# A change to a kernel

A Trainium2 kernel in raw Bass. Each change is traced through the code before it is run; then its result is given, and at the end why.

## The inputs

From the reference program:

~~~python
kernel_name = 'mk_decoder_preln_d4_seqx_r8_b6c9bd'
~~~

The reference program's inputs, by name, type and shape:

~~~text
x: float32 [16, 64, 256]
ctx_512: float32 [16, 64, 64]
L0_attn_Wq: float32 [192, 256]
L0_attn_Wk: float32 [192, 256]
L0_attn_Wv: float32 [384, 256]
L0_attn_Wb: float32 [6, 256]
L0_attn_Wa: float32 [6, 256]
L0_attn_A_log: float32 [6]
L0_attn_dt_bias: float32 [6]
L0_attn_conv_wq: float32 [192, 4]
L0_attn_conv_wk: float32 [192, 4]
L0_attn_conv_wv: float32 [384, 4]
L0_attn_Wg: float32 [384, 256]
L0_attn_norm_w: float32 [64]
L0_attn_Wo: float32 [256, 384]
L0_ffn_gate_w: float32 [256, 8]
L0_ffn_fc1_w: float32 [8, 256, 256]
L0_ffn_fc1_b: float32 [8, 256]
L0_ffn_fc2_w: float32 [8, 256, 256]
L0_ffn_fc2_b: float32 [8, 256]
L0_ffn_alpha: float32 [8]
L1_attn_Wa: float32 [64, 256]
L1_attn_ba: float32 [64]
L1_attn_Wb: float32 [64, 256]
L1_attn_bb: float32 [64]
L1_attn_Wout: float32 [256, 64]
L1_attn_bout: float32 [256]
L1_xattn_Wq: float32 [2048, 256]
L1_xattn_w_kc_q: float32 [16, 128, 192]
L1_xattn_w_kc_kv: float32 [16, 128, 64]
L1_xattn_W_qr: float32 [16, 192, 64]
L1_xattn_W_kr: float32 [16, 64, 64]
L1_xattn_Wo: float32 [256, 2048]
L1_ffn_Wg: float32 [8, 256, 256]
L1_ffn_Wu: float32 [8, 256, 256]
L1_ffn_Wd: float32 [8, 256, 256]
L1_ffn_Ga: float32 [2, 256, 64]
L1_ffn_Gb: float32 [2, 64, 256]
L1_ffn_Ua: float32 [2, 256, 64]
L1_ffn_Ub: float32 [2, 64, 256]
L1_ffn_Da: float32 [2, 256, 64]
L1_ffn_Db: float32 [2, 64, 256]
L1_ffn_Wr: float32 [256, 8]
L1_ffn_temperature: float32 [1]
L2_attn_Wq: float32 [16, 256, 16]
L2_attn_bq: float32 [16, 16]
L2_attn_Wk: float32 [16, 256, 16]
L2_attn_bk: float32 [16, 16]
L2_attn_Wv: float32 [16, 256, 16]
L2_attn_bv: float32 [16, 16]
L2_attn_Wo: float32 [256, 256]
L2_attn_bo: float32 [256]
L2_xattn_Wq: float32 [2048, 256]
L2_xattn_w_kc_q: float32 [16, 128, 192]
L2_xattn_w_kc_kv: float32 [16, 128, 64]
L2_xattn_W_qr: float32 [16, 192, 64]
L2_xattn_W_kr: float32 [16, 64, 64]
L2_xattn_Wo: float32 [256, 2048]
L2_ffn_weight: float32 [256, 256]
L2_ffn_scale: float32 [256]
L2_ffn_expert_masks: float32 [32, 256, 256]
L2_ffn_router_w: float32 [32, 256]
L3_attn_Wq_a: float32 [256, 192]
L3_attn_q_norm_w: float32 [192]
L3_attn_Wq_b: float32 [192, 3072]
L3_attn_Wk_rope: float32 [256, 64]
L3_attn_Wkv_a: float32 [256, 64]
L3_attn_kv_norm_w: float32 [64]
L3_attn_Wkv_b: float32 [64, 4096]
L3_attn_Wo: float32 [2048, 256]
L3_ffn_A: float32 [8, 64, 256]
L3_ffn_Bw: float32 [8, 256, 64]
L3_ffn_Wg: float32 [8, 256]
~~~

## The kernel

This version passes the check below. Parts that the changes do not touch are left out, as marked.

~~~python
from contextlib import ExitStack, contextmanager
import concourse.bass as bass
from concourse import mybir
P = 128
BATCH, SEQ, D = 16, 64, 256
TOK = BATCH * SEQ
NT = TOK // P
KC = D // P
BANK = 512
EPS_LN = 1e-5
ALU = mybir.AluOpType
ACT = mybir.ActivationFunctionType
# ... lines 13 to 23 left out
    def take(self, *dims, rows=P, dt=F32):
        n = 1
        for d in dims:
            n *= d
        words = (n + 1) // 2 if dt == BF16 else n
        assert self.at + words <= self.cols, (self.at, words, self.cols)
        ap = self.tensor[0:rows, self.at:self.at + words]
        self.at += words
        if dt not in (F32, F32R):
            ap = ap.bitcast(dt)
        if len(dims) > 1:
            names = "abcde"[:len(dims)]
            ap = ap.rearrange("p (" + " ".join(names) + ") -> p " + " ".join(names),
                              **{c: d for c, d in zip(names[1:], dims[1:])})
        return ap
# ... lines 39 to 55 left out
        self.eng, self.sem, self.n = eng, sem, 0
# ... lines 57 to 65 left out
def bc(ap, dim, n):
    lst = [list(p) for p in ap.ap]
    lst.insert(dim, [0, n])
    return bass.AP(tensor=ap.tensor, offset=ap.offset, ap=lst)
# ... lines 70 to 92 left out
def layernorm(k, eps=EPS_LN):
    nc, x, h, hT, ps = k.nc, k.x, k.h, k.hT, k.ps
    stats, mv, std, rstd = k.nstats, k.nmv, k.nstd, k.nrstd
# ... lines 96 to 146 left out
def norm_scale(k, s, act, i, grouped=False):
    nc = k.nc
    act.wait_ge(s["n_shift"], i + 1)
    for j in (2 * i, 2 * i + 1):
        to, of = k.h[:, j, :], k.x[:, j, :]
        if grouped:
            to = to.rearrange("p (g n d) -> p n g d", g=GQA_G, d=GQA_D)
            of = of.rearrange("p (n g d) -> p n g d", g=GQA_G, d=GQA_D)
        nc.scalar.activation(to, of, ACT.Identity, bias=k.nshift[:, j:j + 1],
                             scale=k.nrstd[:, j:j + 1]).then_inc(s["n_normed"], 1)
# ... lines 157 to 182 left out
    d, eng = k.dram, k.nc.sync
# ... lines 184 to 194 left out
GQA_KV, GQA_G, GQA_D = 8, 4, 8
def load_gqa(k, w, sem):
    d, eng = k.dram, k.nc.sync
# ... lines 198 to 200 left out
    for half in range(2):
# ... lines 202 to 206 left out
    for half in range(2):
# ... lines 208 to 210 left out
def stage_gqa(k, w):
    nc, ps, x = k.nc, k.ps, k.x
# ... lines 213 to 222 left out
    scale = float(GQA_D) ** -0.5
# ... lines 224 to 226 left out
    def lift(eng, copy, s, j, half):
        eng.wait_ge(s["topped"], j + 1)
        copy(qa[lows[half], j % 3, :, :, :].rearrange("p b g q -> p b (g q)"), bc(ps[lows[half], 6, 0:D], 1, 2)).then_inc(s["lifted"], 1)
# ... lines 230 to 235 left out
    with k.stage("masked", "minus", "keyed", "vzero", "vones", "vals", "asked", "queried", "scored", "maxed", "topped", "lifted",
# ... lines 237 to 324 left out
        def _(pool):
# ... lines 326 to 329 left out
            pool.wait_ge(w.sem, w.loaded)
# ... lines 331 to 343 left out
        def _(act):
# ... lines 345 to 350 left out
            def exps(j, b):
# ... lines 352 to 354 left out
                nc.scalar.activation(pT[:, b, :, :].rearrange("p m q -> p (m q)"),
                                     ps[:, 2 + 2 * b:4 + 2 * b, :].rearrange("p a q -> p (a q)"), ACT.Exp,
                                     scale=scale).then_inc(s["expd"], 1)
            query(0)
            for t in range(NT + 1):
# ... lines 360 to 367 left out
                if t == 0:
                    act.wait_ge(w.sem, w.loaded)
                    act.wait_ge(s["vzero"], 1)
                    for g in range(2):
                        r = slice(64 * g, 64 * g + 64)
                        nc.scalar.copy(vb[r, :, :, g, 0:8], w.vt[r, :, :].rearrange("p b (m n d) -> p b m n d", n=2, d=8)[:, :, :, g, :]).then_inc(s["vals"], 1)
# ... lines 374 to 384 left out
        def _(dve):
# ... lines 386 to 403 left out
            dve.wait_ge(w.sem, w.loaded)
            nc.vector.tensor_tensor(mask, bc(w.gmask[:, 0:4], 1, 2), bc(w.gmask[:, 4:8], 1, 2), ALU.add).then_inc(s["masked"], 1)
            dve.wait_ge(s["masked"], 1)
            for rows in (slice(32, 64), slice(96, 128)):
                nc.vector.tensor_copy(mask[rows, :, :].rearrange("p b n -> p (b n)"), k.ident[rows, rows.start:rows.start + 8]).then_inc(s["masked"], 1)
# ... lines 409 to 424 left out
NH, DH = 16, 64
# ... lines 426 to 439 left out
def attend(k, block, s, t, key_rows, q_of, q_hooks, scale, causal=None, turn_banks=(2, 3), turned=True, lag=2):
    nc, ps, x = k.nc, k.ps, k.x
    @block.tensor
    def _(pe):
        def scores(h):
# ... lines 445 to 451 left out
            for b in range(BATCH):
                tok, at = b * SEQ, (b // 2) * SEQ
                last = nc.tensor.matmul(ps[64 * (b % 2):64 * (b % 2) + 64, 4 + hh, at:at + SEQ],
                                        q_of(h)[:, tok:tok + SEQ], t.kk[r0:r1, tok:tok + SEQ],
                                        start=causal is None, stop=True, skip_group_check=causal is not None,
                                        tile_position=(r0, 64 * (b % 2)))
# ... lines 458 to 506 left out
    def _(act):
        def copy_context(u, hh):
            act.wait_ge(s["pv"], u + 1)
            for jj in range(2):
                dst = t.ctxT[64 * hh:64 * hh + 64, u, :].rearrange("p (a j b q) -> p a j b q", j=2, b=2, q=SEQ)[:, :, jj]
                src = ps[64 * jj:64 * jj + 64, 6:8, :].rearrange("p c (a b e q) -> p (c a) b e q", a=2, b=2, e=2)[:, :, :, hh]
                nc.scalar.copy(dst, src).then_inc(s["ctx"], 1)
        for h in range(NH + lag + 5):
# ... lines 515 to 521 left out
            if lag + 2 <= h < NH + lag + 2:
# ... lines 523 to 526 left out
                nc.scalar.copy(t.pT[:, (g // 2) % 2, g % 2, :, :].rearrange("p a b -> p (a b)"), ps[:, turn_banks[g % 2], :]).then_inc(s["copied"], 1)
            if lag <= h < NH + lag:
                g = h - lag
                act.wait_ge(s["centred"], g + 1)
                nc.scalar.activation(t.pr[:, g % 3, :, :], t.pr[:, g % 3, :, :], ACT.Exp, scale=scale).then_inc(s["expd"], 1)
# ... lines 532 to 577 left out
def load_latent_cross(k, w, sem, L):
    d, eng = k.dram, k.nc.sync
# ... lines 580 to 594 left out
    else:
        w.kcq = r.take(NH, 192)
        of = d["const_rope192"]
        for e in range(2):
            eng.dma_start(w.table[64 * e:64 * e + 64, :, 0:2, :], of[0:64]).then_inc(sem, 16)
            for half in range(2):
                rows = slice(64 * half + 32 * e, 64 * half + 32 * e + 32)
                eng.dma_start(w.table[rows, 0, 2, :], of[64:96, 0, half]).then_inc(sem, 16)
                eng.dma_start(w.table[rows, 1, 2, :], of[64:96, 1, 1 - half]).then_inc(sem, 16)
# ... lines 604 to 606 left out
        rows = slice(64 * hh, 64 * hh + 64)
# ... lines 608 to 616 left out
def fold_cross(k, w, t, c1, qf):
    nc, ps = k.nc, k.ps
# ... lines 619 to 621 left out
    with k.stage("czero", "vzero", "vals", "c1", "c1s", "pm", "pms", "qf", "qfs", "rope", "dup", "kkT", "kks") as (block, s):
        @block.tensor
        def _(pe):
            pe.wait_ge(w.sem, w.loaded)
            def first_products(g):
                if g >= 2:
                    pe.wait_ge(s["c1s"], g - 1)
                for p in range(2):
                    for tile, apart, at_row, width, first in ((0, 64, 0, 64, 0), (1, 64, 0, 64, 96), (2, 32, 0, 32, 64), (2, 32, 64, 32, 160)):
                        at = (3 * p + tile) * DH
                        for e in range(2):
                            r, to = slice(64 * e, 64 * e + 64), at_row + apart * e
# ... lines 634 to 636 left out
            def output_products(g):
                if g:
                    pe.wait_ge(s["pms"], g)
                for i in range(4):
                    h = 4 * g + i
                    last = nc.tensor.matmul(ps[64 * (h % 2):64 * (h % 2) + 64, 2, (i // 2) * D:(i // 2 + 1) * D],
                                            w.kckv[:, h, :], w.wo[:, h, :], start=True, stop=True,
                                            tile_position=(0, 64 * (h % 2)))
# ... lines 645 to 670 left out
        def _(act):
            for g in range(4):
# ... lines 673 to 675 left out
                for e in range(2):
                    own = slice(64 * e, 64 * e + 64)
                    made = ps[:, 5 * (g % 2) + e, 0:384].rearrange("p (n a d) -> p n a d", n=2, a=3)
                    nc.scalar.copy(c1[own, 2 * g:2 * g + 2, 0:2, own], made[own, :, 0:2, :])
                    for lower in (32 * e, 64 + 32 * e):
                        ins = nc.scalar.copy(c1[lower:lower + 32, 2 * g:2 * g + 2, 2, own], made[lower:lower + 32, :, 2, :])
                ins.then_inc(s["c1s"], 1)
                act.wait_ge(s["pm"], g + 1)
                nc.scalar.copy(t.pm[:, 2 * g:2 * g + 2, :].rearrange("p a d -> p (a d)"), ps[:, 2, :]).then_inc(s["pms"], 1)
        @block.vector
        def _(dve):
            dve.wait_ge(w.sem, w.loaded)
# ... lines 688 to 701 left out
            for h in range(NH):
                dve.wait_ge(s["qf"], h + 1)
                e = h % 2
                made = ps[:, 3 + e, 0:384].rearrange("p (c q) -> p c q", c=2)
                nc.vector.tensor_copy(qf[:, :, h // 2, 0:2, 64 * e:64 * e + 64], made.rearrange("p c (a q) -> p c a q", a=2)[:, :, :, 0:64])
                nc.vector.tensor_copy(qf[:, :, h // 2, 2, :].rearrange("p c (a e q) -> p c a e q", a=2, e=2)[:, :, :, e],
                                      made.rearrange("p c (a q) -> p c a q", a=2)[:, :, :, 64:96]).then_inc(s["qfs"], 1)
# ... lines 709 to 713 left out
def stage_L1_both(k, w):
    nc, ps = k.nc, k.ps
# ... lines 716 to 726 left out
    S = 64
    turned_in = (6, 7)
    with k.stage("proj", "tanh", "cut", "scan", "out", "hb", "xh", "xs", "vzero", "vals", "c1", "c1s", "c2", "c2s", "nf", "nfs",
                 "pm", "pms", "rope", "kkT", "kks", *NORM_SEMS) as (block, s):
        @block.tensor
        def _(pe):
# ... lines 733 to 774 left out
            def output_products(g):
                if g:
                    pe.wait_ge(s["pms"], g)
                for i in range(4):
                    h = 4 * g + i
                    last = nc.tensor.matmul(ps[64 * (h % 2):64 * (h % 2) + 64, 2, (i // 2) * D:(i // 2 + 1) * D],
                                            w.kckv[:, h, :], w.wo[:, h, :], start=True, stop=True,
                                            tile_position=(0, 64 * (h % 2)))
                last.then_inc(s["pm"], 1)
            pe.wait_ge(w.sem, w.loaded)
# ... lines 785 to 820 left out
        def _(act):
            def copy_first(g):
# ... lines 823 to 826 left out
                for e in range(2):
                    ins = nc.scalar.copy(cv[:, e], ps[0:96, e, 0:256].rearrange("p (a i d) -> p a i d", a=2, i=2))
                ins.then_inc(s["c1s"], 1)
            def copy_output(g):
                act.wait_ge(s["pm"], g + 1)
                nc.scalar.copy(pm[:, 2 * g:2 * g + 2, :].rearrange("p a d -> p (a d)"), ps[:, 2, :]).then_inc(s["pms"], 1)
            def copy_queries(g):
                act.wait_ge(s["nf"], g + 1)
                nc.scalar.copy(nf[:, :, 4 * g:4 * g + 4, :], ps[:, 4:6, :].rearrange("p c (i d) -> p c i d", d=P)[:, :, :, 0:DH]).then_inc(s["nfs"], 1)
            act.wait_ge(w.sem, w.loaded)
            for g, dst in enumerate((a, b)):
# ... lines 838 to 865 left out
        def _(pool):
            nc.gpsimd.memset(kvt, 0.0).then_inc(s["vzero"], 1)
            pool.wait_ge(w.sem, w.loaded)
# ... lines 869 to 872 left out
        def _(dve):
            def copy_second(g):
# ... lines 875 to 877 left out
                nc.vector.tensor_copy(c2[:, g % 2, :, :], ps[:, 3, :].rearrange("p (i d) -> p i d", d=P)[:, :, 0:DH]).then_inc(s["c2s"], 1)
            dve.wait_ge(w.sem, w.loaded)
            cos, sin = bc(w.rope[:, 0, :], 1, 8), w.rope[:, 1, :]
            for e in range(2):
                o, i = slice(32 * e, 32 * e + 32), slice(32 - 32 * e, 64 - 32 * e)
# ... lines 883 to 889 left out
            for jj in range(2):
                rows = slice(64 * jj, 64 * jj + 64)
# ... lines 892 to 918 left out
    qb = w.region.take(2, TOK)
    with k.stage(*CORE_SEMS) as (block, s):
        def pe_q(pe, h):
# ... lines 922 to 924 left out
            for c in range(KC):
                last = nc.tensor.matmul(ps[:, half, :], nf[:, c, 2 * u:2 * u + 2, :].rearrange("p h d -> p (h d)"),
                                        k.hT[:, c, half * BANK:(half + 1) * BANK], start=c == 0, stop=c == KC - 1)
            last.then_inc(s["q_proj"], 1)
        def act_q(act, h):
# ... lines 930 to 933 left out
            nc.scalar.copy(qb[:, u % 2, half * BANK:(half + 1) * BANK], ps[:, half, :]).then_inc(s["q_ready"], 1)
        attend(k, block, s, t, lambda h: (64 * (h % 2), 64 * (h % 2) + 64),
               lambda h: qb[64 * (h % 2):64 * (h % 2) + 64, (h // 2) % 2, :],
               {"pe": pe_q, "act": act_q, "ready": lambda h: 2 * (h // 2) + 2}, 1.0)
def none(*_):
    pass
def stage_L2_xattn(k, w):
    nc, ps = k.nc, k.ps
# ... lines 942 to 944 left out
    kvt = k.work.take(8, 2, DH)
    c1 = k.work.take(NH // 2, 3, P)
    w.region.at = 2 * 3 * SEQ
    kk = w.region.take(TOK)
# ... lines 949 to 952 left out
    qb = w.region.take(2, TOK)
# ... lines 954 to 960 left out
    with k.stage("cosed", "sined", "roped", *CORE_SEMS) as (block, s):
# ... lines 962 to 981 left out
        def dve_q(dve, v):
# ... lines 983 to 992 left out
            for half in range(2):
                there, here = slice(64 - 64 * half, 128 - 64 * half), slice(64 * half, 64 * half + 64)
                nc.vector.tensor_tensor(by_seq(sn[there, 2, :]), by_seq(seen[here, 2, :]),
                                        bc(w.table[here, 1, 2, :], 1, 4), ALU.mult).then_inc(s["sined"], 1)
        def copy_q(act, v):
# ... lines 998 to 1001 left out
            nc.scalar.copy(qb[:, u % 2, part * D:(part + 1) * D], ps[:, 2, 0:D]).then_inc(s["q_ready"], 1)
        def act_q(act, h):
# ... lines 1004 to 1011 left out
        attend(k, block, s, t, lambda h: (64 * (h % 2), 64 * (h % 2) + 64),
               lambda h: qb[64 * (h % 2):64 * (h % 2) + 64, (h // 2) % 2, :],
               {"pe": lambda pe, h: pe_q(pe, 2 * h), "pe_b": lambda pe, h: pe_q(pe, 2 * h + 1),
                "act": act_q, "act_b": lambda act, h: copy_q(act, 2 * h),
                "dve": lambda dve, h: dve_q(dve, 2 * h), "dve_b": lambda dve, h: dve_q(dve, 2 * h + 1), "ready": lambda h: 4 * (h // 2) + 4,
                "pe_last": lambda pe: narrow(pe, 2 * NH - 1), "act_last": lambda act: copy_q(act, 2 * NH - 1)},
# ... lines 1018 to 1024 stand in the diff
    w.qnT = r.take(NH, 192)
# ... lines 1026 to 1039 stand in the diff
    eng.dma_start(w.vT, d[p + "WvT"]).then_inc(sem, 16)
    eng.dma_start(w.wo, d[p + "Wo"].rearrange("(h p) d -> p h d", p=P)).then_inc(sem, 16)
    eng.dma_start(w.rope, d["const_rope64b"]).then_inc(sem, 16)
    of = d["const_rope64T"]
    eng.dma_start(w.ropeT[:, 0, :], of[:, 0, :]).then_inc(sem, 16)
# ... lines 1045 to 1066 stand in the diff
    with k.stage("sorted", "lat", "sq", "mean", "std", "rstd", "qn", "km", "kvn", "kra", "krb") as (block, s):
        @block.tensor
        def _(pe):
            pe.wait_ge(w.sem, w.loaded)
            for j in range(NT):
                for c in range(KC):
                    last = nc.tensor.matmul(ps[:, j, 0:384], k.hT[:, c, j * P:(j + 1) * P], w.all[:, c, :],
                                            start=c == 0, stop=c == KC - 1)
                last.then_inc(s["lat"], 1)
# ... lines 1076 to 1086 stand in the diff
                act.wait_ge(s["lat"], j + 1)
                if j:
                    act.wait_ge(s["sq"], 2 * j)
                nc.scalar.activation(sq, ps[:, j, 0:192], ACT.Square, accum_out=ss[:, 0, j:j + 1]).then_inc(s["sq"], 1)
                act.wait_ge(s["sq"], 2 * j + 1)
# ... lines 1092 to 1097 stand in the diff
            dve.wait_ge(s["sq"], 2 * NT)
            dve.wait_ge(w.sem, w.loaded)
            krv = kr[:, 0:8, :]
            nc.vector.tensor_tensor(km[:, :, 64:128], ps[:, :, 256:320], bc(w.rope[:, 0, :], 1, NT), ALU.mult).then_inc(s["kra"], 1)
            nc.vector.tensor_tensor(krv, ps[:, :, 320:384], bc(w.rope[:, 1, :], 1, NT), ALU.mult).then_inc(s["kra"], 1)
            dve.wait_ge(s["kra"], 2)
            nc.vector.tensor_tensor(km[:, :, 64:128], km[:, :, 64:128], krv, ALU.add).then_inc(s["krb"], 1)
            for g, n in ((0, 192), (1, 64)):
                nc.vector.tensor_scalar(ss[:, g, :], ss[:, g, :], 1.0 / n, EPS, ALU.mult, ALU.add).then_inc(s["mean"], 1)
            dve.wait_ge(s["std"], 1)
# ... lines 1108 to 1114 stand in the diff
    with k.stage("vzero", "t_qn", "t_km", "c_qn", "c_km", "c_lat", "t_kv", "kvs") as (block, s):
        @block.tensor
        def _(pe):
            for g in range(2):
# ... lines 1119 to 1125 stand in the diff
                last.then_inc(s["t_km"], 1)
            hold(k, 6, 10)
            pe.wait_ge(s["c_qn"], 2)
            pe.wait_ge(s["c_lat"], 2)
            for n in range(8):
                last = nc.tensor.transpose(ps[:, 0, n * DH:(n + 1) * DH], lat[:, n * P:(n + 1) * P], k.ident[0:64, 0:64])
            last.then_inc(s["t_kv"], 1)
        @block.gpsimd
        def _(pool):
            nc.gpsimd.memset(kvt, 0.0).then_inc(s["vzero"], 1)
        @block.vector
        def _(dve):
# ... lines 1138 to 1144 stand in the diff
                nc.vector.tensor_copy(kk[:, g * BANK:(g + 1) * BANK], ps[:, 4 + g, :]).then_inc(s["c_km"], 1)
                for jp in range(2):
                    ins = nc.vector.tensor_copy(
                        lat[:, (2 * g + jp) * 256:(2 * g + jp + 1) * 256].rearrange("p (b j t) -> p b j t", b=2, j=2),
                        ps[0:64, 4 + g, jp * 256:(jp + 1) * 256].rearrange("p (j b t) -> p b j t", j=2, b=2))
                ins.then_inc(s["c_lat"], 1)
            dve.wait_ge(s["t_kv"], 1)
            dve.wait_ge(s["vzero"], 1)
            for jj in range(2):
                rows = slice(64 * jj, 64 * jj + 64)
                nc.vector.tensor_copy(kvt[rows, :, jj, :], ps[rows, 0, :].rearrange("p (n d) -> p n d", d=DH)).then_inc(s["kvs"], 1)
    w.region.at = w.mark
    t = Latent(w.region, w.region, kk, kvt, w.pm, Region(k.h.rearrange("p j d -> p (j d)"), NT * D))
    cs = w.region.take(2, BANK)
    by_seq = lambda ap: ap.rearrange("p (b t) -> p b t", t=SEQ)
# ... lines 1160 to 1178 stand in the diff
            if u >= 2:
                act.wait_ge(s["scored"], 2 * u - 2)
            for e in range(2):
                nc.scalar.copy(qb[0:64, 2 * (u % 2) + e, tok], ps[64 * e:64 * e + 64, 1, :]).then_inc(s["q_top"], 1)
        def dve_q(dve, v):
            dve.wait_ge(s["r_proj"], v + 1)
# ... lines 1185 to 1187 left out
            for to, of in ((slice(0, 64), slice(64, 128)), (slice(64, 128), slice(0, 64))):
                nc.vector.tensor_tensor(by_seq(sn[to, v % 2, :]), by_seq(ps[of, 0, :]), bc(w.ropeT[of, 1, :], 1, 8),
                                        ALU.mult).then_inc(s["sined"], 1)
        @block.gpsimd
        def _(pool):
            for v in range(NH):
                u, tok = place(v)
                pool.wait_ge(s["cosed"], v + 1)
                pool.wait_ge(s["sined"], 2 * v + 2)
                pool.wait_ge(s["q_top"], 2 * v + 2)
                for e in range(2):
                    for half in range(2):
                        made = slice(64 * half + 32 * e, 64 * half + 32 * e + 32)
                        last = nc.gpsimd.tensor_tensor(qb[64 + 32 * half:96 + 32 * half, 2 * (u % 2) + e, tok], cs[made, v % 2, :],
# ... lines 1202 to 1208 stand in the diff
        self.mx, self.eq, self.mr = room.take(NT), room.take(NT, E), room.take(NT)
def pick_first(k, chain, vals, f, sel, picked=None):
    nc = k.nc
    E = vals.shape[-1]
# ... lines 1213 to 1241 left out
    d, eng, r = k.dram, k.nc.sync, w.region
# ... lines 1243 to 1253 left out
def stage_L0_ffn(k, w):
    nc, ps, x, E = k.nc, k.ps, k.x, 8
# ... lines 1256 to 1260 left out
    act1 = r.take(2, KC, TOK)
    combT = r.take(TOK, rows=E)
    h_top, h_rest = k.rounded.take(KC, TOK, dt=F32R), k.rounded.take(KC, TOK, dt=F32R)
    w_top, w_rest = k.rounded.take(2, KC, P, dt=F32R), k.rounded.take(2, KC, P, dt=F32R)
    half_weights = lambda q: w.fc1[:, q // 2, :, (q % 2) * P:(q % 2 + 1) * P]
    with k.stage("h_top", "h_rest", "w_top", "w_rest", "logits", "shifted", "exps", "chain", "comb", "combT", "cT", "h1", "gelu", "y", "acc", "bias", "biased",
# ... lines 1267 to 1270 left out
        def _(pe):
            pe.wait_ge(w.sem, w.loaded)
            route_logits(k, pe, w.gate, E, s["logits"])
            for e in range(E + 1):
                if e < E:
                    for m in range(2):
# ... lines 1277 to 1280 left out
                        for half in range(2):
# ... lines 1282 to 1284 left out
                            for c in range(KC):
                                for part, (a, b) in enumerate(((w_top, h_top), (w_top, h_rest), (w_rest, h_top))):
                                    last = nc.tensor.matmul(ps[:, 2 * m + half, :], a[:, q % 2, c, :],
                                                            b[:, c, half * BANK:(half + 1) * BANK],
                                                            start=c == 0 and part == 0, stop=c == KC - 1 and part == 2)
                            last.then_inc(s["h1"], 1)
                if e == 1:
                    pe.wait_ge(s["comb"], 1)
                    for j in range(NT):
                        last = nc.tensor.transpose(ps[0:E, 5 + j // 4, (j % 4) * P:(j % 4 + 1) * P], comb[:, j, :], k.ident)
# ... lines 1295 to 1322 left out
        def round_weights(act, q):
            nc.scalar.copy(w_top[:, q % 2], half_weights(q)).then_inc(s["w_top"], 1)
        @block.scalar
        def _(act):
            for c in range(KC):
                nc.scalar.copy(h_top[:, c, :], k.hT[:, c, :]).then_inc(s["h_top"], 1)
            act.wait_ge(w.sem, w.loaded)
# ... lines 1330 to 1333 left out
            for e in range(E):
                if e >= 2:
                    act.wait_ge(s["y"], 4 * (e - 1))
                for m in range(2):
                    for half in range(2):
                        act.wait_ge(s["h1"], 4 * e + 2 * m + half + 1)
                        nc.scalar.activation(act1[:, e % 2, m, half * BANK:(half + 1) * BANK], ps[:, 2 * m + half, :], ACT.Gelu,
# ... lines 1341 to 1345 left out
        def _(dve):
# ... lines 1347 to 1350 left out
            dve.wait_ge(w.sem, w.loaded)
# ... lines 1352 to 1382 left out
def load_L1_ffn(k, w, sem):
    d, eng, r = k.dram, k.nc.sync, w.region
    w.g, w.u, w.d = r.take(8, KC, D), r.take(8, KC, D), r.take(8, KC, D)
    w.low = [(r.take(2, D, rows=64), r.take(2, D, rows=64)) for _ in range(3)]
# ... lines 1387 to 1390 left out
    for (a, b), n in zip(w.low, "GUD"):
# ... lines 1392 to 1397 left out
def stage_L1_ffn(k, w):
    import math
    nc, ps, x, E = k.nc, k.ps, k.x, 8
# ... lines 1401 to 1412 left out
    with k.stage("h_top", "h_rest", "w_top", "w_rest", "low", "lowed", "logits", "z", "sig", "dist", "expd", "chain", "gu", "silu", "mid", "y", "acc",
# ... lines 1414 to 1417 left out
        def _(pe):
            pe.wait_ge(w.sem, w.loaded)
            route_logits(k, pe, w.router, E, s["logits"])
            def low_rank(part):
# ... lines 1422 to 1424 left out
                last.then_inc(s["low"], 1)
# ... lines 1426 to 1462 left out
        def _(pool):
            for q in range(2 * E):
                pool.wait_ge(s["w_top"], 2 * q + 2)
                for i, t in enumerate(half_weights(q)):
                    nc.gpsimd.tensor_tensor(w_rest[:, q % 2, i], t, w_top[:, q % 2, i], ALU.subtract).then_inc(s["w_rest"], 1)
        def round_weights(act, q):
            if q == 12:
                act.wait_ge(s["lowed"], 6)
            for i, t in enumerate(half_weights(q)):
                nc.scalar.copy(w_top[:, q % 2, i], t).then_inc(s["w_top"], 1)
        @block.scalar
        def _(act):
            for c in range(KC):
                nc.scalar.copy(h_top[:, c, :], k.hT[:, c, :]).then_inc(s["h_top"], 1)
            act.wait_ge(w.sem, w.loaded)
# ... lines 1478 to 1481 left out
            nc.scalar.activation(wt, dist, ACT.Exp, scale=-1.0 / 0.1).then_inc(s["expd"], 1)
            nc.scalar.activation(fb, dist, ACT.Exp, scale=-1.0 / 0.3).then_inc(s["expd"], 1)
# ... lines 1484 to 1492 left out
        def _(dve):
# ... lines 1494 to 1497 left out
            dve.wait_ge(w.sem, w.loaded)
# ... lines 1499 to 1501 left out
            def add_low(part):
                dve.wait_ge(s["low"], part + 1)
# ... lines 1504 to 1534 left out
            def products(e):
                for i in range(4):
# ... lines 1537 to 1540 left out
                    nc.vector.tensor_tensor(mid[:, e % 2, i // 2, (i % 2) * BANK:(i % 2 + 1) * BANK], sil[:, n % 2, :],
# ... lines 1542 to 1563 left out
def load_L2_ffn(k, w, sem):
    d, eng, r = k.dram, k.nc.sync, w.region
    w.mask = r.take(32, KC, D)
    w.wT, w.router, w.scale = k.fixed.take(KC, D), k.fixed.take(KC, 32), k.fixed.take(D)
# ... lines 1568 to 1570 left out
    eng.dma_start(w.scale, row_on_all(d[p + "scale"])).then_inc(sem, 16)
# ... lines 1572 to 1574 left out
BLOCKS = (TOK - 32) // P + 32
def stage_L2_ffn(k, w):
    nc, ps, x, h, E = k.nc, k.ps, k.x, k.h, 32
    MAGIC = 1.5 * 2 ** 23
    GROUP, LOADS, STORES, TURNED, WEIGHTS = 3, 4, 3, 3, 4
# ... lines 1580 to 1586 left out
    before, every = r.take(P, dt=BF16), r.take(P, dt=BF16)
# ... lines 1588 to 1599 left out
    with k.stage("logits", "shifted", "exps", "chain", "ternary", "masked", "order", "sel", "ranks", "spots", "table",
                 "sent", "slots0", "slots1", "slots2", "slots3", "sorted", "sortedT", "y", "ys", "kept0", "kept1", "kept2",
                 *(f"back{j}" for j in range(NT)), "added", "nope", "noped", "pm", "pms", *NORM_SEMS) as (block, s):
        loaded = lambda g: (s[f"slots{g % LOADS}"], 16 * (g // LOADS + 1))
        kept = lambda g: (s[f"kept{g % STORES}"], 16 * (g // STORES + 1))
        @block.tensor
        def _(pe):
            def turn(b):
                g, n = divmod(b, GROUP)
                if n == 0:
                    pe.wait_ge(*loaded(g))
                if b >= 4:
                    pe.wait_ge(s["sortedT"], b - 3)
                for c in range(KC):
                    last = nc.tensor.transpose(ps[:, b % 4, c * P:(c + 1) * P], slots[:, g % LOADS, n, c * P:(c + 1) * P], k.ident)
                last.then_inc(s["sorted"], 1)
# ... lines 1616 to 1620 left out
                for c in range(KC):
                    last = nc.tensor.matmul(ps[:, 4 + b % 4, 0:D], sortedT[:, b % TURNED, c, :], weight[:, b % WEIGHTS, c, :],
                                            start=c == 0, stop=c == KC - 1)
                last.then_inc(s["y"], 1)
            def fold_nope(g):
# ... lines 1626 to 1635 stand in the diff
                    pe.wait_ge(s["pms"], g - 1)
                for i in range(4):
                    at = 4 * g + i
                    last = nc.tensor.matmul(ps[64 * (at % 2):64 * (at % 2) + 64, g % 2, (i // 2) * D:(i // 2 + 1) * D],
                                            k.next.vT[:, at, :], k.next.wo[:, at, :], start=True, stop=True,
                                            tile_position=(0, 64 * (at % 2)))
                last.then_inc(s["pm"], 1)
            pe.wait_ge(w.sem, w.loaded)
# ... lines 1644 to 1653 left out
            pe.wait_ge(k.next.sem, k.next.loaded)
# ... lines 1655 to 1657 left out
            pe.wait_ge(s["noped"], 4)
# ... lines 1659 to 1668 left out
        def _(act):
            act.wait_ge(s["shifted"], 1)
            nc.scalar.activation(pr, pr, ACT.Exp).then_inc(s["exps"], 1)
            def copy_turned(b):
                act.wait_ge(s["sorted"], b + 1)
                if b >= TURNED:
                    act.wait_ge(s["y"], b - TURNED + 1)
# ... lines 1676 to 1683 stand in the diff
            copy_turned(1)
            for b in range(BLOCKS):
                if b + 2 < BLOCKS:
                    copy_turned(b + 2)
                g, n = divmod(b, GROUP)
# ... lines 1689 to 1691 left out
                nc.scalar.copy(ys[:, g % STORES, n, :], ps[:, 4 + b % 4, 0:D]).then_inc(s["ys"], 1)
            norm_scalar_part(k, s, act, (0, 1))
        @block.sync
        def _(sp):
            def load(g):
                sem, _ = loaded(g)
                if g >= LOADS:
                    sp.wait_ge(s["sorted"], GROUP * (g - LOADS + 1))
# ... lines 1700 to 1728 left out
        def _(dve):
# ... lines 1730 to 1736 left out
            dve.wait_ge(w.sem, w.loaded)
# ... lines 1738 to 1740 left out
            nc.vector.tensor_tensor(w.wT, w.wT, bc(w.scale, 1, KC), ALU.mult).then_inc(s["ternary"], 1)
# ... lines 1742 to 1756 left out
            row = slice(0, 1)
# ... lines 1758 to 1778 left out
def load_L3_ffn(k, w, sem):
    d, eng, r = k.dram, k.nc.sync, w.region
    w.a, w.b, w.router = r.take(KC, BANK), r.take(4, D), r.take(KC, 8)
# ... lines 1782 to 1786 left out
def stage_L3_ffn(k, w):
    nc, ps, x, E, R = k.nc, k.ps, k.x, 8, 64
# ... lines 1789 to 1794 left out
    low, lowT = r.take(2, BANK), r.take(2, BANK)
    with k.stage("logits", "shifted", "exps", "chain", "low", "kept", "turned", "copied", "y", "added") as (block, s):
        @block.tensor
        def _(pe):
            pe.wait_ge(w.sem, w.loaded)
            route_logits(k, pe, w.router, E, s["logits"])
            for i in range(NT + 2):
                if i < NT:
# ... lines 1803 to 1806 left out
                    last.then_inc(s["low"], 1)
                if 1 <= i <= NT:
# ... lines 1809 to 1812 left out
                    for q in range(4):
                        last = nc.tensor.transpose(ps[:, 2 + j % 2, q * P:(q + 1) * P], low[:, j % 2, q * P:(q + 1) * P], k.ident)
# ... lines 1815 to 1824 left out
        def _(act):
            act.wait_ge(s["shifted"], 1)
            nc.scalar.activation(pr, pr, ACT.Exp).then_inc(s["exps"], 1)
            for j in range(NT):
# ... lines 1829 to 1831 left out
                nc.scalar.copy(lowT[:, j % 2, :], ps[:, 2 + j % 2, :]).then_inc(s["copied"], 1)
        @block.vector
        def _(dve):
# ... lines 1835 to 1840 left out
            for j in range(NT + 2):
                if j < NT:
                    dve.wait_ge(s["low"], j + 1)
                    if j >= 2:
                        dve.wait_ge(s["turned"], j - 1)
                    nc.vector.tensor_tensor(low[:, j % 2, :].rearrange("p (e r) -> p e r", r=R),
# ... lines 1847 to 1851 left out
    d, eng, r = k.dram, k.nc.sync, w.region
# ... lines 1853 to 1862 left out
def stage_L2_attn(k, w):
    nc, ps, x = k.nc, k.ps, k.x
    k.work.clear()
    r = w.region
    qT, kexp = r.take(KC, TOK), r.take(KC, 2, TOK)
# ... lines 1868 to 1872 left out
    with k.stage("bk", "qk", "copied", "xb") as (block, s):
        @block.tensor
        def _(pe):
            pe.wait_ge(w.sem, w.loaded)
# ... lines 1877 to 1884 left out
        def _(pool):
            pool.wait_ge(w.sem, w.loaded)
            nc.gpsimd.tensor_tensor(x, x, bc(w.bo, 1, NT), ALU.add).then_inc(s["xb"], 1)
        @block.vector
        def _(dve):
            dve.wait_ge(w.sem, w.loaded)
# ... lines 1891 to 1897 left out
        def _(act):
            act.wait_ge(w.sem, w.loaded)
            act.wait_ge(s["bk"], 2)
            for m in range(2):
                act.wait_ge(s["qk"], m + 3)
                for g in range(2):
                    nc.scalar.activation(kexp[:, m, g, :], ps[:, 4 + 2 * m:6 + 2 * m, :].rearrange("p a b -> p (a b)"), ACT.Identity,
                                         bias=bk[:, g, m:m + 1], scale=w.pmask[:, g:g + 1]).then_inc(s["copied"], 1)
    blank = k.work.take(D)
    with k.stage("v", "vzero", "vals", "scored", "maxed", "centred", "expd", "summed", "recip", "probs", "turned", "copied", "pv",
# ... lines 1908 to 1914 left out
        def _(pe):
# ... lines 1916 to 1947 left out
            def weigh(u):
# ... lines 1949 to 1952 left out
                for b in range(BATCH):
                    last = nc.tensor.matmul(ps[32 * i:32 * i + 32, 4 + b // 8, (b % 8) * SEQ:(b % 8 + 1) * SEQ],
                                            vblk[:, b, u, :, :].rearrange("p g d -> p (g d)"),
                                            pT[:, u % 2, b // 2, 64 * (b % 2):64 * (b % 2) + 64], start=True, stop=True,
                                            tile_position=(0, 32 * i))
# ... lines 1958 to 1980 left out
        def copy_turned(act, u):
# ... lines 1982 to 1984 left out
            for n in range(2):
                nc.scalar.copy(pT[:, u % 2, 4 * n:4 * n + 4, :].rearrange("p a b -> p (a b)"), ps[:, 2 + n, :]).then_inc(s["copied"], 1)
# ... lines 1987 to 1991 left out
        def _(act):
            for u in range(8):
                act.wait_ge(s["centred"], u + 1)
                nc.scalar.activation(pr[:, u % 2, :, :], pr[:, u % 2, :, :], ACT.Exp, scale=0.25).then_inc(s["expd"], 1)
# ... lines 1996 to 2004 left out
        def _(dve):
            dve.wait_ge(s["vzero"], 1)
            for n in range(4):
                dve.wait_ge(s["v"], n + 1)
                for g in range(2):
                    rows = slice(64 * g, 64 * g + 64)
                    ins = nc.vector.tensor_copy(vblk[rows, 4 * n:4 * n + 4, :, g, :],
                                                ps[rows, n, :].rearrange("p (b h d) -> p b h d", b=4, d=16))
                ins.then_inc(s["vals"], 1)
# ... lines 2014 to 2046 left out
    d, eng, r = k.dram, k.nc.sync, w.region
# ... lines 2048 to 2052 left out
    w.rows = r.take(2, NH0)
# ... lines 2054 to 2067 left out
    for half in range(2):
# ... lines 2069 to 2073 left out
def stage_L0_attn(k, w):
    nc, ps, x = k.nc, k.ps, k.x
# ... lines 2076 to 2088 left out
    with k.stage("proj", "conv", "silu", "gate", "gated", "ba", "bac") as (block, s):
        @block.tensor
        def _(pe):
            pe.wait_ge(w.sem, w.loaded)
# ... lines 2093 to 2128 left out
        def _(act):
# ... lines 2130 to 2138 left out
            nc.scalar.copy(decay, ba[:, :, 6:12]).then_inc(s["bac"], 1)
# ... lines 2140 to 2142 left out
    with k.stage("z", "az", "e", "ln", "ea", "g", "sq", "ss", "lns", "rinv", "unit", "vT", "vc", "wn") as (block, s):
        @block.tensor
        def _(pe):
            for n in range(4):
# ... lines 2147 to 2152 left out
                last.then_inc(s["ss"], 1)
# ... lines 2154 to 2164 left out
        def _(act):
            act.wait_ge(s["az"], 1)
            nc.scalar.activation(e, az, ACT.Exp, scale=-1.0).then_inc(s["e"], 1)
# ... lines 2168 to 2171 left out
            for n in (0, 2):
                for m in (n, n + 1):
                    act.wait_ge(s["ss"], m + 1)
# ... lines 2175 to 2178 left out
                for m in (n, n + 1):
                    act.wait_ge(s["lns"], m + 1)
                    nc.scalar.activation(rinv[:, m % 2, :], rinv[:, m % 2, :], ACT.Exp, scale=-0.5).then_inc(s["rinv"], 1)
        @block.vector
        def _(dve):
# ... lines 2184 to 2195 left out
            for n in range(4):
                if n + 2 < 4:
                    dve.wait_ge(s["ss"], n + 1)
# ... lines 2199 to 2208 left out
    k.work.at, r.at = mark
# ... lines 2210 to 2228 left out
    with k.stage(*names) as (block, s):
# ... lines 2230 to 2238 left out
        def _(pe):
# ... lines 2240 to 2247 left out
            def products(h, q, bank):
                n, rows = h // 3, slice(32 * (h % 3), 32 * (h % 3) + 32)
                for j in range(NT):
                    for half, own in enumerate(halves):
                        last = nc.tensor.matmul(ps[own, bank, j * SEQ:(j + 1) * SEQ], qk[rows, 2 + n, tokens(j, half)],
                                                qk[rows, q + n, tokens(j, half)], start=True, stop=True,
                                                tile_position=(32 * (h % 3), SEQ * half))
# ... lines 2255 to 2269 left out
            def first(h, l):
# ... lines 2271 to 2297 left out
            def solve(h):
                pe.wait_ge(s["R"], nth(h, 5, 5))
                for j in range(NT):
                    for half, own in enumerate(halves):
                        last = nc.tensor.matmul(ps[own, 3 * (h % 2), j * DV0:(j + 1) * DV0], Rm[h % 4][own, j, :],
                                                vt[own, j, h * DV0:(h + 1) * DV0], start=True, stop=True,
                                                tile_position=(SEQ * half, SEQ * half))
# ... lines 2305 to 2383 left out
        def _(act):
# ... lines 2385 to 2389 left out
            def copy_w(h, l):
# ... lines 2391 to 2393 left out
                nc.scalar.copy(flat(Wm[h % 2]), ps[:, 3 * (h % 2), :]).then_inc(s["Ws"], 1)
            for h in range(2):
                exps(h)
            for pair in range(3):
# ... lines 2398 to 2403 left out
                for h in (a, b):
# ... lines 2405 to 2407 left out
                    nc.scalar.copy(flat(Um[h % 2]), ps[:, 3 * (h % 2), :]).then_inc(s["Us"], 1)
# ... lines 2409 to 2413 left out
        def _(dve):
# ... lines 2415 to 2440 left out
            for own in halves:
                nc.vector.tensor_copy(eye[own, :], k.ident[own, own]).then_inc(s["eye"], 1)
# ... lines 2443 to 2474 left out
    k.work.at = mark[0] + NT * 384
    sq, oT = r.take(NT, 384), k.work.take(NT, 3, P)
    ss, std = k.work.take(NT, NH0), k.work.take(NT, NH0)
    heads = lambda t: t.rearrange("p j (h d) -> p j h d", d=DV0)
    with k.stage("sq", "ss", "eps", "std", "rstd", "on", "og", "turned", "copied", "y", "added",
                 *NORM_SEMS) as (block, s):
        @block.scalar
        def _(act):
            nc.scalar.activation(sq, o_tm, ACT.Square).then_inc(s["sq"], 1)
            act.wait_ge(s["eps"], 1)
            nc.scalar.activation(std, ss, ACT.Sqrt).then_inc(s["std"], 1)
            for j in range(NT):
                act.wait_ge(s["turned"], j + 1)
                nc.scalar.copy(oT[:, j, :, :].rearrange("p a b -> p (a b)"), ps[:, j % 4, 0:384]).then_inc(s["copied"], 1)
# ... lines 2489 to 2505 left out
        def _(dve):
            dve.wait_ge(s["sq"], 1)
            nc.vector.tensor_reduce(ss.rearrange("p j h -> p (j h)"), sq.rearrange("p j (h d) -> p (j h) d", d=DV0), AX.X, ALU.add).then_inc(s["ss"], 1)
            dve.wait_ge(s["ss"], 1)
            nc.vector.tensor_scalar(ss, ss, 1.0 / DV0, 1e-5, ALU.mult, ALU.add).then_inc(s["eps"], 1)
            dve.wait_ge(s["std"], 1)
            nc.vector.reciprocal(ss, std).then_inc(s["rstd"], 1)
# ... lines 2513 to 2553 left out
def decoder(nc, dram, out):
    with ExitStack() as ctx:
# ... lines 2556 to 2558 left out
        arena = ctx.enter_context(nc.sbuf_tensor("fixed", [P, fixed_cols], F32))
        wreg = [ctx.enter_context(nc.sbuf_tensor(f"weights{i}", [P, W_COLS[i]], F32)) for i in range(2)]
        work_cols = total - fixed_cols - sum(W_COLS)
        k.ps = ctx.enter_context(nc.psum_tensor("ps", [P, 8, BANK], F32))
        fixed = Region(arena, fixed_cols)
        k.fixed = fixed
# ... lines 2565 to 2567 left out
        k.ident = fixed.take(P)
# ... lines 2569 to 2694 left out
~~~

## The check

Each version is built for the chip and then run in the instruction-level simulator with its race detector on. The run must end, and the outputs must be finite and agree with the reference within bounds. A version can fail by a data race, a semaphore race, a deadlock, NaN or inf, wrong values, a read of memory that it has not written, or a refusal by the build. The simulator fills memory that was never written with NaN and refuses most reads of bytes that still belong to an earlier tile.

## Change 1, to the kernel above

~~~diff
--- before.py
+++ after.py
@@ -1018,7 +1018,7 @@
                1.0, turn_banks=(3, 3), lag=3)
 def load_L3_attn(k, w, sem):
     d, eng, r = k.dram, k.nc.sync, w.region
-    w.nope = r.take(2, NH // 2, P, rows=96)
+    w.nope, w.low = r.take(NH // 2, P), r.take(NH // 2, P)
     w.pm = r.take(NH // 2, D)
     w.all = r.take(KC, 384)
     w.mark = r.at
@@ -1026,14 +1026,14 @@
     w.kT = r.take(NH, DH)
     w.vT = r.take(NH, DH)
     w.wo = r.take(NH, D)
-    w.rot = r.take(2, NH, DH, rows=96)
+    w.rot, w.rot_low = r.take(NH, DH), r.take(NH, DH, rows=64)
     w.rope = k.fixed.take(2, DH)
     w.ropeT = k.fixed.take(2, SEQ)
-    w.qw = k.fixed.take(2, rows=96)
+    w.qw, w.qw_low = k.fixed.take(3), k.fixed.take(2)
     w.kw = k.fixed.take(DH)
     p = "L3_attn_"
-    for a in range(2):
-        eng.dma_start(w.rot[:, a, :, :], d[p + "Wq_rot"][96 * a:96 * a + 96]).then_inc(sem, 16)
+    eng.dma_start(w.rot, d[p + "Wq_rot"][0:P]).then_inc(sem, 16)
+    eng.dma_start(w.rot_low, d[p + "Wq_rot"][P:192]).then_inc(sem, 16)
     eng.dma_start(w.all, d[p + "Wall"].rearrange("(c p) s -> p c s", p=P)).then_inc(sem, 16)
     eng.dma_start(w.qnT, d[p + "Wq_nopeT"]).then_inc(sem, 16)
     eng.dma_start(w.kT, d[p + "WkT"]).then_inc(sem, 16)
@@ -1045,22 +1045,26 @@
     for n in range(4):
         rows = slice(32, 64) if n < 2 else slice(0, 32)
         eng.dma_start(w.ropeT[32 * n:32 * n + 32, 1, :], of[rows, 1, :]).then_inc(sem, 16)
-    eng.dma_start(w.qw, d[p + "q_norm_w"]).then_inc(sem, 16)
+    of = d[p + "q_norm_w"]
+    eng.dma_start(w.qw[0:96, 1:3], of).then_inc(sem, 16)
+    eng.dma_start(w.qw[96:P, 0:2], of[0:32]).then_inc(sem, 16)
+    for e in range(2):
+        eng.dma_start(w.qw_low[64 * e:64 * e + 64], of[32:96]).then_inc(sem, 16)
     eng.dma_start(w.kw, row_on_all(d[p + "kv_norm_w"])).then_inc(sem, 16)
-    return 16 * 15
+    return 16 * 18
 def stage_L3_attn(k, w):
     nc, ps = k.nc, k.ps
     k.work.clear()
     EPS = 1e-6
     kk = k.work.take(TOK)
     kvt = k.work.take(8, 2, DH)
-    qnT = k.work.take(2, TOK, rows=96)
-    rot = k.work.take(2, NH // 2, P, rows=96)
+    qnT = k.work.take(2, TOK)
+    rot = k.work.take(NH // 2, P)
     ss = k.work.take(2, NT)
     rstd = k.work.take(2, NT)
     qb = k.work.take(4, TOK)
     sn = k.work.take(2, BANK)
-    qn = k.h.rearrange("p j d -> p (j d)")[:, 0:NT * 192].rearrange("p (j d) -> p j d", j=NT)
+    qn = k.h
     km = qb[:, 0, :].rearrange("p (j d) -> p j d", j=NT)
     sq = qb[:, 1, 0:192]
     kr = qb[:, 2, :].rearrange("p (a d) -> p a d", d=DH)
@@ -1076,11 +1080,12 @@
         @block.gpsimd
         def _(pool):
             pool.wait_ge(w.sem, w.loaded)
-            to = rot.rearrange("p a u (n e q) -> p a u n e q", n=2, e=2)
-            of = w.rot.rearrange("p a (u e) (n q) -> p a u e n q", e=2, n=2)
-            for e in range(2):
-                for n in range(2):
-                    nc.gpsimd.tensor_copy(to[:, :, :, n, e, :], of[:, :, :, e, n, :]).then_inc(s["sorted"], 1)
+            for made, loaded in ((rot, w.rot), (w.low[0:64], w.rot_low)):
+                to = made.rearrange("p u (n e q) -> p u n e q", n=2, e=2)
+                of = loaded.rearrange("p (u e) (n q) -> p u e n q", e=2, n=2)
+                for e in range(2):
+                    for n in range(2):
+                        nc.gpsimd.tensor_copy(to[:, :, n, e, :], of[:, :, e, n, :]).then_inc(s["sorted"], 1)
         @block.scalar
         def _(act):
             for j in range(NT):
@@ -1092,6 +1097,10 @@
                 nc.scalar.activation(sq[:, 0:64], ps[:, j, 192:256], ACT.Square, accum_out=ss[:, 1, j:j + 1]).then_inc(s["sq"], 1)
             act.wait_ge(s["mean"], 2)
             nc.scalar.activation(rstd, ss, ACT.Sqrt).then_inc(s["std"], 1)
+            for j in range(NT):
+                act.wait_ge(s["kvn"], j + 1)
+                nc.scalar.activation(qn[:, j, P:D].rearrange("p (e d) -> p e d", e=2), bc(ps[:, j, P:192], 1, 2), ACT.Copy,
+                                     scale=ss[:, 0, j:j + 1]).then_inc(s["qn"], 1)
         @block.vector
         def _(dve):
             dve.wait_ge(s["lat"], NT)
@@ -1108,7 +1117,7 @@
             nc.vector.reciprocal(ss, rstd).then_inc(s["rstd"], 1)
             dve.wait_ge(s["rstd"], 1)
             for j in range(NT):
-                nc.vector.tensor_scalar(qn[:, j, :], ps[:, j, 0:192], ss[:, 0, j:j + 1], None, ALU.mult).then_inc(s["qn"], 1)
+                nc.vector.tensor_scalar(qn[:, j, 0:P], ps[:, j, 0:P], ss[:, 0, j:j + 1], None, ALU.mult).then_inc(s["qn"], 1)
                 nc.vector.scalar_tensor_tensor(km[:, j, 0:64], ps[:, j, 192:256], ss[:, 1, j:j + 1], w.kw,
                                                ALU.mult, ALU.mult).then_inc(s["kvn"], 1)
     lat = qb[0:64, 1, :]
@@ -1119,7 +1128,7 @@
                 for i in range(4):
                     j = 4 * g + i
                     for a in range(2):
-                        last = nc.tensor.transpose(ps[0:96, 2 * g + a, i * P:(i + 1) * P], qn[:, j, 96 * a:96 * a + 96], k.ident)
+                        last = nc.tensor.transpose(ps[:, 2 * g + a, i * P:(i + 1) * P], qn[:, j, a * P:a * P + P], k.ident)
                 last.then_inc(s["t_qn"], 1)
                 for i in range(4):
                     last = nc.tensor.transpose(ps[:, 4 + g, i * P:(i + 1) * P], km[:, 4 * g + i, :], k.ident)
@@ -1138,7 +1147,7 @@
             for g in range(2):
                 dve.wait_ge(s["t_qn"], g + 1)
                 for a in range(2):
-                    ins = nc.vector.tensor_scalar(qnT[:, a, g * BANK:(g + 1) * BANK], ps[0:96, 2 * g + a, :], w.qw[:, a:a + 1], None,
+                    ins = nc.vector.tensor_scalar(qnT[:, a, g * BANK:(g + 1) * BANK], ps[:, 2 * g + a, :], (w.qw, w.qw_low)[a][:, 1:2], None,
                                                   ALU.mult)
                 ins.then_inc(s["c_qn"], 1)
                 dve.wait_ge(s["t_km"], g + 1)
@@ -1160,19 +1169,18 @@
     with k.stage("r_proj", "n_proj", "q_top", "cosed", "sined", *CORE_SEMS) as (block, s):
         def place(v):
             return v // 2, slice((v % 2) * BANK, (v % 2 + 1) * BANK)
-        def projected(pe, v, kind, made):
+        def projected(pe, v):
             u, tok = place(v)
-            for a in range(2):
-                last = nc.tensor.matmul(ps[:, 1 - kind, :], (w.nope, rot)[kind][:, a, u, :], qnT[:, a, tok], start=a == 0, stop=a == 1)
-            last.then_inc(s[made], 1)
-        def rotated_rows(pe, v):
             if v:
                 pe.wait_ge(s["sined"], 2 * v)
-            projected(pe, v, 1, "r_proj")
-        def other_rows(pe, v):
+            nc.tensor.matmul(ps[:, 0, :], rot[:, u, :], qnT[:, 0, tok], start=True, stop=False)
             if v:
                 pe.wait_ge(s["q_top"], 2 * v)
-            projected(pe, v, 0, "n_proj")
+            nc.tensor.matmul(ps[:, 1, :], w.nope[:, u, :], qnT[:, 0, tok], start=True, stop=False)
+            for to, made in ((0, "r_proj"), (1, "n_proj")):
+                rows = slice(64 * to, 64 * to + 64)
+                nc.tensor.matmul(ps[:, to, :], w.low[rows, u, :], qnT[rows, 1, tok], start=False, stop=True,
+                                 tile_position=(64 * to, 0)).then_inc(s[made], 1)
         def act_q(act, v):
             u, tok = place(v)
             act.wait_ge(s["n_proj"], v + 1)
@@ -1202,7 +1210,7 @@
                                                        sn[made, v % 2, :], ALU.add)
                 last.then_inc(s["q_ready"], 1)
         attend(k, block, s, t, lambda h: (0, P), lambda h: qb[:, 2 * ((h // 2) % 2) + h % 2, :],
-               {"pe": rotated_rows, "pe_b": other_rows, "act": none, "act_b": act_q, "dve": dve_q,
+               {"pe": projected, "act": none, "act_b": act_q, "dve": dve_q,
                 "ready": lambda h: 2 * (h // 2) + 2}, 192 ** -0.5, causal=k.causal, turned=False, lag=3)
 class First:
     def __init__(self, room, E):
@@ -1626,10 +1634,10 @@
                 if g >= 2:
                     pe.wait_ge(s["noped"], g - 1)
                 for i in range(4):
-                    for a in range(2):
-                        last = nc.tensor.matmul(ps[0:96, 2 + g % 2, (a * 4 + i) * DH:(a * 4 + i + 1) * DH],
-                                                k.next.qnT[:, 4 * g + i, 96 * a:96 * a + 96], k.next.kT[:, 4 * g + i, :],
-                                                start=True, stop=True)
+                    for a, (first, to) in enumerate(((0, 0), (P, 64))):
+                        last = nc.tensor.matmul(ps[to:P, 2 + g % 2, (a * 4 + i) * DH:(a * 4 + i + 1) * DH],
+                                                k.next.qnT[:, 4 * g + i, first:first + P - to], k.next.kT[:, 4 * g + i, :],
+                                                start=True, stop=True, tile_position=(0, to))
                 last.then_inc(s["nope"], 1)
             def fold_out(g):
                 if g >= 2:
@@ -1676,8 +1684,9 @@
                 nc.scalar.copy(sortedT[:, b % TURNED].rearrange("p c t -> p (c t)"), ps[:, b % 4, 0:KC * P]).then_inc(s["sortedT"], 1)
             for g in range(4):
                 act.wait_ge(s["nope"], g + 1)
-                nc.scalar.copy(k.next.nope[:, :, 2 * g:2 * g + 2, :],
-                               ps[0:96, 2 + g % 2, :].rearrange("p (a i d) -> p a i d", a=2, i=2)).then_inc(s["noped"], 1)
+                for made, rows, half in ((k.next.nope, slice(0, P), 0), (k.next.low, slice(64, P), 1)):
+                    ins = nc.scalar.copy(made[rows, 2 * g:2 * g + 2, :].rearrange("p u d -> p (u d)"), ps[rows, 2 + g % 2, half * D:half * D + D])
+                ins.then_inc(s["noped"], 1)
                 act.wait_ge(s["pm"], g + 1)
                 nc.scalar.copy(k.next.pm[:, 2 * g:2 * g + 2, :].rearrange("p a d -> p (a d)"), ps[:, g % 2, :]).then_inc(s["pms"], 1)
             copy_turned(0)
~~~

### Trace

1. The hunks in order:
 - `load_L3_attn`: `w.nope`/`w.low` and `w.rot`/`w.rot_low` split 192 rows as 128 + 64. `w.qw` becomes 3 columns, `w.qw_low` has 2, and the load count goes from 15 to 18.
 - `stage_L3_attn` buffers: `qnT` on 128 rows, `rot` as `(NH // 2, P)`, `qn = k.h`.
 - Pool sorts `rot` and `w.low[0:64]`, with 8 increments of `sorted`.
 - ACT writes `qn[:, j, P:D]`, DVE writes `qn[:, j, 0:P]`; both increment `qn`.
 - Transposes fill `ps[:, 2g+a]` on all 128 rows, then DVE scales with `(w.qw, w.qw_low)[a][:, 1:2]`.
 - `projected` replaces two hooks, using banks 0 and 1; `pe_b` goes.
 - `fold_nope` and its ACT copy in `stage_L2_ffn` use banks 2 and 3.

2. Sizes. `w.nope` was 2·8·128 = 2048 columns; now there are 1024 + 1024. `w.rot` was 2·16·64 = 2048; now there are 1024 + 1024. `qnT` stays at 2048 and `rot` falls from 2048 to 1024. In `k.fixed`, `w.qw` goes from 2 columns to 3 + 2, growth of 12 bytes per partition. The value of `fixed_cols` is left out, so that total cannot be formed.

3. Load count. The old list is rot 2, all, qnT, kT, vT, wo, rope (8), ropeT top (9), four rotated pieces (13), qw, kw: 15. The new one has rot 2, the same eleven up to 13, qw 1 + 1 + 2 = 17, kw = 18. `return 16 * 18` matches, so `w.loaded` covers every load.

4. Does `qw` hold the right weights? The old operand `[96, 2]` means column a, row p is weight 96a+p. `w.qw[0:96, 1:3] = of` gives column 1 = weight p. `w.qw[96:P, 0:2] = of[0:32]` gives column 1 of row 96+r = weight 96+r. `w.qw_low[64e+r, 1] = of[32+r, 1]` is weight 128+r for both halves. Column 0 of rows 0 to 95 and column 2 of rows 96 to 127 stay unwritten, but only `[:, 1:2]` is read.

5. `fold_nope`. For a=0: lhsT columns 0:128, output rows 0:128, columns i·64. For a=1: `first=128, to=64`, lhsT columns 128:192, output rows 64:128, columns 256+i·64, `tile_position=(0, 64)`. The output start partition matches the column tile. The last write, i=3, a=1, ends at column 512, exactly one bank. Every product is start and stop at once, so cleared bits harm no sum.

6. The copy. `nope` takes `ps[0:128, bank, 0:256]`; `low[64:128]` takes columns 256:512, all written. Heads 4g..4g+3 of 64 columns land as u=2g, 2g+1 of 128. Only the second copy increments `noped`. Can PE reuse the bank while the first copy reads? The Trainium skill's PSUM page gives that queue as strict FIFO, and `noped >= g-1` for g=2 is copy pair 0, of bank 2. Pair 3 is covered by `noped >= 4`. That closes bank reuse.

7. Who writes `w.low`? Rows 64:128 come from the ACT copies in L2. Rows 0:64 come from Pool after `w.loaded`, from `w.rot_low`, 64 rows against 64 rows. `w.low` lies before `w.mark`, so the later `w.region.at = w.mark` does not hand it out. The permutation `[:, :, n, e, :]` from `[:, :, e, n, :]` is the old one with the a dim dropped. The printed streams show no wait on `sorted`.

8. The ACT/DVE split in the latent stage. For j=0 DVE reads bank 0 twice, and `kvn` reaches 1 at the second. ACT waits `kvn >= 1`, then reads bank 0 while DVE is on bank 1. Middle: ACT on 3 after `kvn >= 4`, DVE on 4 or later. Last: `kvn >= 8` equals the total. DVE is FIFO as well, so its earlier read of bank j is over. DVE's whole-bank rope reads precede through `kra` 2. The scale `ss[:, 0, j]` comes from the reciprocal; DVE waited on `rstd` before any `kvn`, so ACT sees it transitively. ACT's earlier read of `ss` into `rstd` precedes DVE's reciprocal by `std`. Output columns 0:128 and 128:256 do not overlap.

9. Is the ACT operand legal? The input is `[p, 2 (step 0), 64]` in PSUM and the output `[p, 2, 64]` in SBUF. A `[P,1]` scale is an operand ACTIVATE takes; whether the builder wants a special form for `ACT.Copy` is not printed, and the Trainium skill lists a per-partition scale without excluding it. Two engines increment `qn`, but no printed wait reads it.

10. Does `qn = k.h` destroy something? All 2048 columns are now overwritten instead of 1536. The stage reads `k.hT` rather than `k.h`, and the core stage already handed out the full `NT * D`. Every column is written: 0:128 by DVE, 128:256 by ACT.

11. Transposed result. `a=1` carries the low 64 latents twice, so `qnT[0:64, 1]` and `qnT[64:128, 1]` hold latents 128:192. Banks 0 to 3 are filled; bank 0 is reused after `c_qn >= 2`.

12. `projected`. Bank 0: `rot` times latents 0:128 (start), then `w.low[0:64]` times `qnT[0:64, 1]`. Bank 1: `w.nope`, then `w.low[64:128]` times `qnT[64:128, 1]` at row tile 64. Operands share their start partitions. The two half-height tiles can overlap, but they write different banks. On bank 1 the full-height product and the 64-row tile share array rows, and matmuls complete in program order. The groups lie in separate banks, so neither start clears the other.

13. Reuse and deadlock. At v, PE waits `sined >= 2v` and `q_top >= 2v`: v=1 needs 2 and 2, v=8 needs 16, v=15 needs 30, each supplied by v-1. `q_top` of v-1 needs `n_proj >= v`, already given, and `scored >= 2u-2` with u=(v-1)//2. For v=5, u=2, that is 2; for v=15, u=7, it is 12. At an earlier hook position, could these scores be unissued? They are for heads up to 2u-3, whose queries finish at v=2u-3 or before. The hook placement in `attend` is left out. `stage_L1_both` passes no `pe_b`, so the key is optional. Nothing printed makes ACT wait for head v before `act_q(v-1)`.

14. Weighing. The arithmetic and layouts agree, and every printed reuse has a wait. The riskiest new access is ACT's read of `ps[:, j, P:192]` beside DVE, closed by `act.wait_ge(s["kvn"], j + 1)`. The remainder is the earlier `q_top` wait in unseen hook order and the 12 bytes in `fixed`. The forecast is a pass.

Verdict before the run: it passes the check (chance of passing: 82 in 100).

### Result

The version passed the check. It also gave the right result on a Trainium2 chip.

## Why change 1 passed

A near version failed with a data race:

~~~text
PsumBankConflict: PSUM bank conflict (core 0): Activation READ(ps) and the earlier DVE READ(ps) both use PSUM bank 0, partitions 0-31, and nothing orders them: the earlier instruction is DVE instruction #1191 and engine Activation is only synchronized with DVE instructions through #1189.
[cut]
~~~

From that version to this one:

~~~diff
--- before.py
+++ after.py
@@ -1098,6 +1098,6 @@
             act.wait_ge(s["mean"], 2)
             nc.scalar.activation(rstd, ss, ACT.Sqrt).then_inc(s["std"], 1)
-            act.wait_ge(s["rstd"], 1)
             for j in range(NT):
+                act.wait_ge(s["kvn"], j + 1)
                 nc.scalar.activation(qn[:, j, P:D].rearrange("p (e d) -> p e d", e=2), bc(ps[:, j, P:192], 1, 2), ACT.Copy,
                                      scale=ss[:, 0, j:j + 1]).then_inc(s["qn"], 1)
~~~

The place most easily broken is the new split of the query scaling between ACT and DVE, since both engines read the same PSUM bank `ps[:, j, ...]`. For each j, DVE reads bank j twice: `tensor_scalar` takes columns 0:128 and `scalar_tensor_tensor` takes 192:256. ACT reads columns 128:192 of that bank. Disjoint columns give no protection: the Trainium skill's PSUM page says that two engines collide on one bank and quadrant, two reads included.

`act.wait_ge(s["kvn"], j + 1)` keeps it right. `kvn` is raised by the second DVE read of bank j, and the VectorE queue is FIFO, so both reads are over when the wait passes. DVE then only goes to higher banks. The wait also orders the scale `ss[:, 0, j:j + 1]`, because DVE waited on `rstd` before its first read.

The near version had only `act.wait_ge(s["rstd"], 1)` before the loop. That orders the reciprocal but neither later read of bank 0. Its message names Activation READ against DVE READ #1191 in bank 0, with ACT ordered only through #1189. Likely #1189 is the reciprocal and #1191 the first `scalar_tensor_tensor`. The passing version replaces that wait by the one per bank. The pass on the chip agrees. The near version's behaviour on a chip was not run.

The trace in hindsight. The forecast was right. Step 8 decided it: it found the shared bank, tied `kvn` to DVE's second read, and step 14 named that line as the riskiest access.

Step 8 is false in "DVE's whole-bank rope reads": they read columns 256:320 and 320:384 of all eight banks, 128 of 512 columns each. The ordering drawn from it stands. Step 6 takes the strict FIFO queue from the skill: the PSUM page states it, so its conclusion holds.

Step 13 rested on left-out lines of `attend` for hook placement, step 2 on the unprinted `fixed_cols`, and step 9 left open whether the builder takes `ACT.Copy` with a `[P,1]` scale. The result settles all three for this kernel: it builds, it fits, and it ends with right values. The load count of 18, the weight rows in step 4 and the semaphore values in step 13 recount correctly.

To carry over. When part of a PSUM read moves from one engine to another, check that a wait covers the other engine's last access to that bank, reads at disjoint columns included; a wait that only covers the scalar operand is not enough.
